# A change to a kernel

A Trainium2 kernel in raw Bass. Each change is traced through the code before it is run; then its result is given, and at the end why.

## The inputs

From the reference program:

~~~python
kernel_name = 'mk_adaln_d1_jaxref_r8_3c0ce7'
~~~

The reference program's inputs, by name, type and shape:

~~~text
L0_attn_hidden_states: float32 [1, 2048, 256]
L0_attn_in_proj_w: float32 [1024, 256]
L0_attn_conv_w: float32 [512, 1, 4]
L0_attn_conv_b: float32 [512]
L0_attn_x_proj_w: float32 [160, 512]
L0_attn_dt_proj_w: float32 [512, 128]
L0_attn_dt_proj_b: float32 [512]
L0_attn_A_log: float32 [512, 16]
L0_attn_D: float32 [512]
L0_attn_out_proj_w: float32 [256, 512]
L0_ffn_gate_w: float32 [64, 256]
L0_ffn_gu_w: float32 [64, 128, 256]
L0_ffn_dp_w: float32 [64, 256, 64]
L0_ffn_sh_gate_w: float32 [64, 256]
L0_ffn_sh_up_w: float32 [64, 256]
L0_ffn_sh_down_w: float32 [256, 64]
L0_ffn_sh_gate1_w: float32 [1, 256]
L0_c: float32 [1, 256]
L0_wmod: float32 [256, 1536]
~~~

## The kernel

This version passes the check below. Parts that the changes do not touch are left out, as marked.

~~~python
from contextlib import ExitStack
import concourse.bass as bass
from concourse import mybir
P = 128
def adaln_mamba_moe(nc, x_in, in_proj, conv_w, conv_b, x_proj, dt_proj, dt_b, a_log, d_skip,
                    out_proj, router, pair_w, cond, wmod, out):
    fp32 = mybir.dt.float32
    bf16 = mybir.dt.bfloat16
    i32 = mybir.dt.int32
    ALU = mybir.AluOpType
    ACT = mybir.ActivationFunctionType
    AX = mybir.AxisListType
    L, H = x_in.shape
    KH = H // P
    DB = conv_b.shape[1]
    TAPS = conv_w.shape[2]
    N = a_log.shape[2]
    R = dt_proj.shape[0]
    E = router.shape[2] - 1
    PAIRS = pair_w.shape[0]
    T = 512
    CH = L // T
    TT = T // P
    EPS = 1e-5
    BODIES = 8
    SLOTS = 4
    HALVES = 2
# ... lines 28 to 37 left out
    ROUND = PIECES + DB
    FREE = 1
    ctx = ExitStack()
    with ctx:
        def sb(name, shape, dt=fp32):
            return ctx.enter_context(nc.sbuf_tensor(name, shape, dt))
        def sem(name):
            return ctx.enter_context(nc.semaphore(name))
# ... lines 46 to 48 left out
        w_xp = sb("w_xp", [P, DB, R + 2 * N])
        w_dt = sb("w_dt", [R, DB * P])
        b_dt = sb("b_dt", [P, DB])
        a_neg = sb("a_neg", [P, DB, N])
        d_sk = sb("d_sk", [P, DB])
        w_out = sb("w_out", [P, DB, H])
        w_rt = sb("w_rt", [P, KH, E + 1])
        ident = sb("ident", [P, P])
        zeros_bf = sb("zeros_bf", [P, T], bf16)
        c_col = sb("c_col", [P, KH])
        c_th = sb("c_th", [P, KH])
# ... lines 60 to 68 stand in the diff
        x_mid = [sb(f"x_mid{i}", [P, TT, H]) for i in range(2)]
        stats = sb("stats", [P, 2 * TT, 6])
        mean_var = sb("mean_var", [P, 2 * TT, 2])
# ... lines 72 to 78 left out
        z_gate = sb("z_gate", [P, DB, T])
        dt = [sb(f"dt{i}", [P, DB, T]) for i in range(2)]
        dtu = sb("dtu", [P, DB, T])
        y = sb("y", [P, DB, T])
        dt_low = sb("dt_low", [R, T])
# ... lines 84 to 90 stand in the diff
        states = sb("states", [P, HALVES, DB, T])
        prod = sb("prod", [P, 2, 2, T])
        carry = sb("carry", [P, DB, N])
        w_gu = sb("w_gu", [P, SLOTS, GU])
        w_down = sb("w_down", [P, SLOTS, H])
        w_rep = sb("w_rep", [P, SLOTS, T])
        d_diag = w_rep[:, :, 0:P]
# ... lines 98 to 102 left out
        o_fm = tmp_b[:, 0:KH, :]
# ... lines 104 to 112 left out
        bank = [ctx.enter_context(nc.psum_tensor(f"bank{i}", [P, T], fp32)) for i in range(8)]
        gate_ps, up_ps, out_ps = bank[0:2], bank[2], bank[4:6]
        b_ps = bank[3]
        b_ps_first = bank[5]
        def b_in_psum(p, i):
            return p == 0 or not (isinstance(i, int) and i == 0)
        def b_bank(p):
            return b_ps_first if p == 0 else b_ps
# ... lines 121 to 126 stand in the diff
            if in_seam(p, i, c, e):
                return bank[5] if p == 1 else bank[3]
            if p == 0:
                return bank[6 + e]
            return bank[1] if i == 0 and e == 0 else bank[6]
# ... lines 132 to 135 left out
        def piece_bank(index):
            if index < PIECES:
                b = (index - KH) % DB if index < KH + DB else index - KH - DB - 1
                return bank[(6, 7, 2, 3)[b]] if KH <= index < KH + DB or KH + DB < index < PIECES - 1 \
                    else bank[5 if index in (1, PIECES - 1) else 4]
            if index < ROUND + PIECES:
                return bank[4]
            return bank[4] if index % ROUND >= PIECES and index % 2 else bank[7]
# ... lines 144 to 148 left out
        logits_ps, w_ps = bank[3], bank[5]
        after_logits = logits_ps[:, 0:TT * (E + 1)].rearrange("p (t e) -> p t e", e=E + 1)
        e_val, sh_th = after_logits[:, :, 0:E], after_logits[:, :, E:E + 1]
# ... lines 152 to 157 stand in the diff
        dve_setup = sem("dve_setup")
        dve_setup_steps = sem("dve_setup_steps")
        silu_c_th = sem("silu_c_th")
        silu_c_rep = sem("silu_c_rep")
        mod_ready = sem("mod_ready")
        setup_done = sem("setup_done")
# ... lines 164 to 169 stand in the diff
        dve_post = sem("dve_post")
        xn_ready = sem("xn_ready")
        xn2_ready = sem("xn2_ready")
        xn2T_ready = sem("xn2T_ready")
        piece_ready = sem("piece_ready")
        piece_read = sem("piece_read")
# ... lines 176 to 182 left out
        u_th_ready = sem("u_th_ready")
        u_ready = sem("u_ready")
# ... lines 185 to 189 left out
        b_arrived = [sem(f"b_arrived{i}") for i in range(HALVES)]
        c_arrived = [sem(f"c_arrived{i}") for i in range(HALVES)]
        b_ps_ready = sem("b_ps_ready")
# ... lines 193 to 227 left out
            eng.wait_ge(signal, value)
            eng.sem_inc(waits_passed, 1)
        SA, CA, GA, SB, CB, GB = range(6)
        def col(j, k):
# ... lines 232 to 238 stand in the diff
            return slice(0, SH) if is_shared(j) else slice(0, P)
        def at_quarters(eng, p, quarter, piece):
            for k in range(QUARTERS):
                quarter(k // SLOTS, k % SLOTS)
                piece(k)
        @block.sync
# ... lines 245 to 264 stand in the diff
                    .then_inc(x_arrived, 16)
            def write_bc(c):
                sp.wait_ge(piece_read, KH + 2 if c == 0 else reads(c * ROUND + PIECES))
                sp.dma_start(bc_dram[c % 2], bc_low[:]).then_inc(bc_written, 16)
            def load_b(p, i, hf):
                before, body = (p - 1, BODIES - 1) if isinstance(i, int) and i == 0 else (p, i - 1)
                if before > 0 and b_in_psum(before, body):
                    wait_alone(sp, b_ps_ready, b_copies(before, body, hf))
                else:
                    wait_alone(sp, dbu_done[hf], (i + p * BODIES) * 2 + FREE)
                sp.dma_start(b_rep[:, hf, :], bc_dram[p % 2][bass.ds(i * HALVES + hf, 1), :].to_broadcast([P, T])) \
                    .then_inc(b_arrived[hf], 16)
            def load_c(p, i, hf):
                wait_alone(sp, prod_done[hf], (i + p * BODIES) * SLOTS + FREE)
                sp.dma_start(c_repl[:, hf, :],
                             bc_dram[p % 2][bass.ds(i * HALVES + hf + N, 1), :].to_broadcast([P, T])) \
                    .then_inc(c_arrived[hf], 16)
            def load_gate_up(m, j, s):
                if not isinstance(j, int) or j >= SLOTS:
                    sp.wait_ge(up_ready, j - SLOTS + m * PAIRS + 1)
                elif m > 0:
                    sp.wait_ge(up_ready, m * PAIRS - (SLOTS - j) % SLOTS)
                else:
                    sp.wait_ge(conv_ready, 2 * DB)
                sp.dma_start(w_gu[:, s, :], pair_w[bass.ds(j, 1), :, 0:GU].rearrange("a p n -> (a p) n")) \
                    .then_inc(gu_arrived[s], 16)
            def load_down(m, j, s, before):
                wait_alone(sp, pair_done[s], m * LOADS[s] + before + FREE)
                sp.dma_start(w_down[:, s, :], pair_w[bass.ds(j, 1), :, GU:].rearrange("a p n -> (a p) n")) \
                    .then_inc(down_arrived[s], 16)
            def load_routing(m, j, s):
                for e in range(2):
                    sp.dma_start(w_rep[64 * e:64 * e + 64, s, :],
                                 w_dram[m % 2][bass.ds(j * 2 + e, 1), :].to_broadcast([64, T])) \
                        .then_inc(wrep_arrived[s], 16)
            def store(m):
                sp.wait_ge(out_ready, (m + 1) * (TT // 2))
# ... lines 302 to 314 stand in the diff
                    loaded = p > 0 and i == 0
                    if scan and c == 0 and not loaded:
                        load_b(p, i, 1)
                    elif scan and c == 2 and not (isinstance(i, int) and i == BODIES - 1):
                        load_b(p, i + 1, 0)
                    if moe and isinstance(i, int) and i == 1 and c == 0:
                        sp.wait_ge(w_written, 16 * (m + 1))
                        for j in range(SLOTS):
                            load_routing(m, j, j)
                    if scan and c % 2 == 0 and not loaded:
                        load_c(p, i, c // 2)
                    if moe and not (isinstance(i, int) and i <= 1):
# ... lines 327 to 348 left out
                if p + 1 < CH:
                    sp.wait_ge(bc_written, 16 * (p + 2))
# ... lines 351 to 360 left out
            sp.wait_ge(stored, 16 * CH + FREE)
            sp.wait_ge(w_written, 16 * CH)
            sp.wait_ge(bc_written, 16 * CH)
        @block.gpsimd
        def _(pool):
            for signal in prod_done + carry_saved:
                pool.sem_inc(signal, FREE)
            nc.gpsimd.memset(ident[:], 0.0).then_inc(ident_ready, 1)
            pool.wait_ge(ident_ready, 1)
            nc.gpsimd.affine_select(out=ident[:], in_=ident[:], compare_op=ALU.not_equal, fill=1.0, base=0,
                                    pattern=[[-1, P]], channel_multiplier=1).then_inc(ident_ready, 1)
            def make_dtu(p):
# ... lines 373 to 375 left out
                for half in range(1 if p == 0 else 0, 2):
                    blocks = slice(2 * half, 2 * half + 2)
                    pool.wait_ge(dt_ready, p * DB + 2 * half + 2)
                    nc.gpsimd.tensor_tensor(dtu[:, blocks, :], dt[p % 2][:, blocks, :], u[:, blocks, :],
                                            ALU.mult).then_inc(dtu_ready, 1)
            def quarter(p, i, c):
# ... lines 382 to 386 left out
                for e in range(2):
                    d = 2 * r + e
                    pool.wait_ge(scan_done, g * 2 * SLOTS + 2 * c + e + 1 + 2 * FREE)
                    nc.gpsimd.tensor_tensor(prod[:, r, e, :], states[:, hf, d, :], c_repl[:, hf, :],
                                            ALU.mult).then_inc(prod_done[hf], 1)
# ... lines 392 to 394 left out
                    if p > 0:
                        pool.wait_ge(y_started, p)
                        pool.wait_ge(prod_done[hf], g * SLOTS + d + 1 + FREE)
                        nc.gpsimd.tensor_tensor(y[:, d, :], y[:, d, :], prod[:, r, e, :],
                                                ALU.add).then_inc(acc_done, 1)
            def shared_inputs(i):
                pool.wait_ge(b_arrived[1], (i + 1) * 16)
                pool.wait_ge(scan_done, i * 2 * SLOTS + 2 * FREE)
                nc.gpsimd.tensor_tensor(d_bu_shared[:], dtu[:, 2:4, :],
                                        b_rep[:, 1:2, :].to_broadcast([P, 2, T]), ALU.mult) \
# ... lines 405 to 418 stand in the diff
                for c in range(SLOTS):
# ... lines 420 to 425 stand in the diff
                    for c in range(SLOTS):
# ... lines 427 to 434 stand in the diff
                    .then_inc(done, 1)
            def gate_piece(p, k):
                if 1 <= k < 1 + DB:
                    b = k - 1
                    index = p * ROUND + PIECES + b
                    if b == 0:
                        if p > 0:
                            sca.wait_ge(attn_ready, p * (TT // 2))
                    sca.wait_ge(piece_ready, index + 1)
                    nc.scalar.activation(tmp_c[:, b, :], piece_bank(index)[:], ACT.Tanh, scale=0.5) \
                        .then_inc(z_ready, 1)
            def pre_piece(c, k):
                first = c * ROUND
# ... lines 448 to 451 left out
                for b in range(DB):
                    _, tap_slot, _, tanh_slot, _ = conv_slots(c, b)
                    ps = piece_bank(first + KH + b)
                    if k == tanh_slot:
                        sca.wait_ge(conv_ready, c * DB + b + 1)
                        nc.scalar.activation(tmp_b[:, b, :], ps[:], ACT.Tanh).then_inc(u_th_ready, 1)
                for b in range(DB):
                    _, tap_slot, _, tanh_slot, _ = conv_slots(c, b)
                    ps = piece_bank(first + KH + b)
                    if k == tap_slot:
                        sca.wait_ge(piece_ready, first + KH + b + 1)
# ... lines 463 to 465 left out
                        nc.scalar.activation(ps[:], ps[:], ACT.Identity, bias=b_conv[:, b:b + 1],
                                             scale=w_conv[:, b, TAPS - 1:TAPS]).then_inc(tap_ready, 1)
                if 6 <= k < 6 + KH:
                    index = first + k - 6
                    sca.wait_ge(piece_ready, index + 1)
                    modulate(h_attn, piece_bank(index), CA, SA, k - 6, piece_read)
                elif k == 18:
                    index = first + KH + DB
                    sca.wait_ge(piece_ready, index + 1)
                    nc.scalar.activation(dt_low[:], piece_bank(index)[:], ACT.Copy).then_inc(piece_read, 1)
                elif 20 <= k < 20 + DB:
                    b = k - 20
                    index = first + KH + DB + 1 + b
                    sca.wait_ge(piece_ready, index + 1)
                    nc.scalar.activation(dt[c % 2][:, b, :], piece_bank(index)[:], ACT.Identity,
                                         bias=b_dt[:, b:b + 1]).then_inc(piece_read, 1)
                elif k == 25:
# ... lines 483 to 485 left out
                    sca.wait_ge(piece_ready, index + 1)
                    nc.scalar.activation(bc_low[:], piece_bank(index)[0:2 * N, :], ACT.Copy) \
                        .then_inc(piece_read, 1)
            def softplus(c):
                sca.wait_ge(piece_read, reads(c * ROUND + PIECES))
# ... lines 491 to 494 left out
            def start_y(p):
                sca.wait_ge(gated, p * DB)
                sca.wait_ge(u_ready, (p + 1) * DB)
                for b in range(DB):
                    last = nc.scalar.activation(y[:, b, :], u[:, b, :], ACT.Copy, scale=d_sk[:, b:b + 1])
                last.then_inc(y_started, 1)
            def decay(p, i, c, e):
                unit = (i + p * BODIES) * 2 * SLOTS + 2 * c + e
                d = 2 * (c % 2) + e
                sca.wait_ge(scan_done, unit - da_banks(p, i, c, e) + 1 + 2 * FREE)
                nc.scalar.activation(da_bank(p, i, c, e)[:], dt[p % 2][:, d, :], ACT.Exp,
# ... lines 506 to 512 stand in the diff
                nc.scalar.activation(b_bank(p)[:], b_rep[:, hf, :], ACT.Copy).then_inc(b_ps_ready, 1)
            def pair_tanh(m, j, q):
# ... lines 515 to 517 left out
                nc.scalar.activation(act[rows, q, :], gate_ps[q][rows, :], ACT.Tanh, scale=0.5).then_inc(th_ready, 1)
            def outputs(m):
                for k in range(KH):
                    sca.wait_ge(o_ready, m * KH + k + 1)
                    nc.scalar.activation(o_fm[:, k, :], out_ps[k][:], ACT.Copy,
                                         scale=gb_col[:, k:k + 1]).then_inc(ofm_ready, 1)
            def router(p, k):
# ... lines 525 to 531 left out
                elif k == 2:
# ... lines 533 to 538 left out
            def first_chunk():
                def take_conv(b):
                    ps = piece_bank(KH + b)
                    sca.wait_ge(piece_ready, KH + b + 1)
                    if b == 0:
                        sca.wait_ge(hist_saved, 1)
                    nc.scalar.activation(u_raw[:, b, TAPS - 1:], ps[:], ACT.Copy).then_inc(u_raw_ready, 1)
# ... lines 546 to 566 stand in the diff
                sca.wait_ge(piece_ready, KH + DB + 2)
                nc.scalar.activation(bc_low[:], piece_bank(PIECES - 1)[0:2 * N, :], ACT.Copy).then_inc(piece_read, 1)
                for b in range(DB):
                    sca.wait_ge(piece_ready, KH + DB + 2 + b + 1)
                    nc.scalar.activation(dt[0][:, b, :], piece_bank(KH + DB + 1 + b)[:], ACT.Softplus,
                                         bias=b_dt[:, b:b + 1]).then_inc(dt_ready, 1)
# ... lines 573 to 584 stand in the diff
                    return p + 1 < CH and k in (AHEAD if moe else AHEAD_FIRST)
                def quarter(i, c):
                    if scan and moe and i == 0:
                        if c == 0:
                            decay(p, 0, 2, 1)
                        elif c == 1:
                            decay(p, 0, 3, 0)
                            decay(p, 0, 3, 1)
                        elif c == 3:
                            first_decay(1, 0)
                        return
                    if scan and not (runs_ahead(i * SLOTS + c - 1) or moe and i == 1 and c == 0):
                        first_decay(i, c)
                    if moe and i > 0:
                        pair_tanh(m, (i - 1) * SLOTS + c, c % 2)
                    if scan:
                        decay(p, i, c, 1)
# ... lines 602 to 611 stand in the diff
                    sca.wait_ge(dt_ready, DB)
                at_quarters(sca, p, quarter, piece)
                late = list(range(PAIRS - LATE, PAIRS)) if moe else []
                for j in late[:1]:
                    pair_tanh(m, j, j % 2)
                if p + 1 < CH:
                    softplus(p + 1)
                    nc.scalar.activation(c_th[:], c_th[:], ACT.Exp)
                for j in late[1:3]:
                    pair_tanh(m, j, j % 2)
                if p + 1 < CH:
# ... lines 623 to 625 left out
                    start_y(p + 1)
                    decay(p + 1, 0, 0, 1)
# ... lines 628 to 633 stand in the diff
                        modulate(h_moe, bank[6 + k], CB, SB, k, moe_ready)
                if p + 1 < CH:
                    sca.wait_ge(moe_ready, p * KH + 1)
                    decay(p + 1, 0, 1, 1)
                    if moe:
                        sca.wait_ge(inter_ready, p * PAIRS + 1)
                    decay(p + 1, 0, 2, 0)
                if moe:
                    outputs(m)
        @block.vector
        def _(dve):
            v = nc.vector
            def steps(counted, base):
                count = [base]
                def step(ins):
                    ins.then_inc(counted, 1)
                    count[0] += 1
                def sync():
                    dve.wait_ge(counted, count[0])
                return step, sync
            step, sync = steps(dve_setup_steps, 0)
# ... lines 655 to 663 left out
            def norm_root(step, sync, first, end):
                cols = slice(first, end)
# ... lines 666 to 682 left out
            def norm_apply(dst, src, first, ready):
                for t in range(TT):
                    last = v.tensor_scalar(dst[:, t, :], src[:, t, :], mean_var[:, first + t, 0:1],
                                           rstd[:, first + t:first + t + 1], ALU.subtract, ALU.mult)
                last.then_inc(ready, 1)
            def setup():
# ... lines 689 to 693 left out
                step(v.memset(carry[:], 0.0))
                step(v.memset(u_raw[:, :, T:T + TAPS - 1], 0.0))
                step(v.memset(w_tok[:], 0.0))
                step(v.memset(ones[:], 1.0))
                dve.wait_ge(silu_c_th, 1)
                step(v.scalar_tensor_tensor(c_col[:], c_th[:], 1.0, c_col[:], ALU.add, ALU.mult))
                sync()
                step(v.tensor_scalar(c_col[:], c_col[:], 0.5, None, ALU.mult))
                sync()
                for k in range(KH):
                    last = v.tensor_scalar(c_rep[:, k, :], ones[:], c_col[:, k:k + 1], None, ALU.mult)
                last.then_inc(silu_c_rep, 1)
            def setup_attention():
                dve.wait_ge(mod_ready, 1)
                v.tensor_copy(mod_col[:, SA * KH:SA * KH + KH], gate_ps[0][:, SA * KH:SA * KH + KH])
# ... lines 709 to 740 stand in the diff
                if 1 <= k < 1 + DB:
                    b = k - 1
                    dve.wait_ge(z_ready, p * DB + b + 1)
                    v.scalar_tensor_tensor(z_gate[:, b, :], tmp_c[:, b, :], 1.0,
                                           piece_bank(p * ROUND + PIECES + b)[:], ALU.add, ALU.mult) \
                        .then_inc(z_read, 1)
            def pre_piece(c, k):
                for b in range(DB):
# ... lines 749 to 755 stand in the diff
                    _, _, conv_slot, _, u_slot = conv_slots(c, b)
                    ps = piece_bank(c * ROUND + KH + b)
                    if k == conv_slot and c != 1:
                        dve.wait_ge(tap_ready, c * DB + b + 1)
                        for tap in range(TAPS - 1):
                            ins = v.scalar_tensor_tensor(ps[:], u_raw[:, b, tap:tap + T], w_conv[:, b, tap:tap + 1],
                                                         ps[:], ALU.mult, ALU.add)
# ... lines 763 to 767 left out
            def inputs(p, i, c):
# ... lines 769 to 776 left out
                    return
                in_psum = b_in_psum(p, i)
# ... lines 779 to 785 stand in the diff
                v.tensor_tensor(d_bu[:, r], dtu[:, 2 * r:2 * r + 2, :],
                                b_row.to_broadcast([P, 2, T]), ALU.mult) \
                    .then_inc(dbu_done[hf], 1)
            def unit(p, i, c, e):
# ... lines 790 to 798 left out
                v.tensor_tensor_scan(states[:, hf, d, :], da_bank(p, i, c, e)[:], d_input[:, e, :],
                                     carry[:, d, bass.ds(i * HALVES + hf, 1)], ALU.mult, ALU.add) \
# ... lines 801 to 806 left out
            def pair_up(m, j, q):
# ... lines 808 to 811 left out
                v.tensor_tensor(gate_ps[q][rows, :], act[rows, q, :], up, ALU.mult).then_inc(product_ready, 1)
            def pair_weigh(m, j, s, arrivals):
# ... lines 814 to 819 left out
                v.tensor_tensor(inter[rows, q, :], gate_ps[q][rows, :], w_rep[rows, s, :], ALU.mult).then_inc(inter_ready, 1)
# ... lines 821 to 827 left out
            def gating(p):
# ... lines 829 to 833 left out
                for b in range(DB):
                    v.scalar_tensor_tensor(tmp_c[:, b, :], bank[b][:] if p == 0 else y[:, b, :], 0.5,
                                           z_gate[:, b, :], ALU.mult, ALU.mult).then_inc(gated, 1)
            def next_stats(c):
                dve.wait_ge(xn_ready, c)
                dve.wait_ge(x_arrived, (c + 1) * 16)
                norm_stats(post_step, post_sync, x_tok[c % 3], TT)
            def residual(p):
# ... lines 842 to 844 left out
                for k in range(TT // 2):
                    tiles = slice(2 * k, 2 * k + 2)
                    dve.wait_ge(attn_ready, p * (TT // 2) + k + 1)
                    v.tensor_tensor(x[:, tiles, :], bank[6 + k][:].rearrange("p (t h) -> p t h", h=H),
                                    x_tok[p % 3][:, tiles, :], ALU.add).then_inc(x_free, 1)
# ... lines 850 to 858 left out
            def router(p, k):
                if k == 0:
# ... lines 861 to 867 left out
                    v.tensor_scalar(neg_max[:], top8[:, :, 0], -1.0, None, ALU.mult).then_inc(negmax_ready, 1)
# ... lines 869 to 872 left out
                elif k == 1:
# ... lines 874 to 882 left out
                    for t in range(TT):
                        last = v.tensor_scalar(w_tok[:, t, 0:E], e_val[:, t, :], e_sum[:, t:t + 1], 0.5,
                                               ALU.mult, ALU.mult)
# ... lines 886 to 890 left out
            def first_chunk():
                def conv(b):
                    dve.wait_ge(tap_ready, b + 1)
                    ps = piece_bank(KH + b)
                    for tap in range(TAPS - 1):
                        ins = v.scalar_tensor_tensor(ps[:], u_raw[:, b, tap:tap + T], w_conv[:, b, tap:tap + 1],
                                                     ps[:], ALU.mult, ALU.add)
                        if tap < TAPS - 2:
                            pre_step(ins)
# ... lines 900 to 909 stand in the diff
                norm_stats(pre_step, pre_sync, x_tok[0], TT)
# ... lines 911 to 932 stand in the diff
                scan, moe = p < CH, p > 0
                m = p - 1
                def quarter(i, c):
                    pair = moe and not (isinstance(i, int) and i == 0)
# ... lines 937 to 942 stand in the diff
                        unit(p, i, c, 1)
                    elif not scan:
# ... lines 945 to 948 left out
                    elif i == 0:
# ... lines 950 to 952 left out
                        elif c < SLOTS - 1:
# ... lines 954 to 1012 left out
                if p + 2 < CH:
                    dve.wait_ge(piece_ready, (p + 1) * ROUND + KH)
                    norm_apply(x_norm_in, x_tok[(p + 2) % 3], TT, xn_ready)
            finish(CH - 1)
        @block.tensor
        def _(pe):
            mm = nc.tensor.matmul
            def setup():
                for signal in pair_done + summed:
                    pe.sem_inc(signal, FREE)
                pe.wait_ge(zeros_ready, 1)
# ... lines 1024 to 1043 stand in the diff
                last.then_inc(mod_ready, 1)
            def piece_free(index):
                done = index - pieces_in_flight(index)
# ... lines 1047 to 1049 left out
                if KH <= last < KH + DB:
                    pe.wait_ge(u_ready, c * DB + last - KH + 1)
                elif last >= PIECES:
                    pe.wait_ge(z_read, c * DB + last - PIECES + 1)
                else:
                    pe.wait_ge(piece_read, reads(done))
            def in_proj_piece(index, b):
# ... lines 1057 to 1060 left out
                last.then_inc(piece_ready, 1)
            def gate_piece(p, k):
                if k < DB:
                    in_proj_piece(p * ROUND + PIECES + k, DB + k)
            def pre_piece(c, k):
                first = c * ROUND
                if 5 <= k < 5 + KH:
# ... lines 1068 to 1070 left out
                    pe.wait_ge(xn_ready, c + 1)
# ... lines 1072 to 1074 left out
                    last.then_inc(piece_ready, 1)
                for b in range(DB):
                    if k == conv_slots(c, b)[0]:
                        if b == 0:
                            pe.wait_ge(piece_read, reads(first + KH))
# ... lines 1080 to 1088 left out
                if k in (17, 23):
# ... lines 1090 to 1092 left out
                    dst = piece_bank(index)[:] if k == 17 else piece_bank(index)[0:2 * N, :]
                    for b in range(DB):
                        pe.wait_ge(u_ready, c * DB + b + 1)
                        last = mm(dst, w_xp[:, b, rows], u[:, b, :], start=(b == 0), stop=(b == DB - 1))
                    last.then_inc(piece_ready, 1)
                elif 19 <= k < 19 + DB:
# ... lines 1099 to 1101 left out
                    pe.wait_ge(piece_read, reads(first + KH + DB + 1))
                    mm(piece_bank(index)[:], w_dt[:, b * P:(b + 1) * P], dt_low[:], start=True, stop=True) \
                        .then_inc(piece_ready, 1)
# ... lines 1105 to 1148 left out
            def sum_states(i, c):
                hf, r = c // 2, c % 2
                pe.wait_ge(prod_done[hf], i * SLOTS + 2 * r + 2 + FREE)
                for e in range(2):
                    last = mm(bank[2 * r + e][:], ident[:], prod[:, r, e, :], start=False, stop=False,
                              skip_group_check=True)
# ... lines 1155 to 1165 left out
            def attn_out(p):
                if p == 0:
                    pe.wait_ge(w_out_gated, 1)
# ... lines 1169 to 1193 left out
            def router(p, k):
# ... lines 1195 to 1204 left out
            def first_chunk():
                def project(b, rows, dst):
                    return mm(dst, w_xp[:, b, rows], u[:, b, :], start=(b == 0), stop=(b == DB - 1))
                for kh in range(KH):
                    pe.wait_ge(xn_ready, 1)
                    for t in range(TT):
                        last = nc.tensor.transpose(piece_bank(kh)[:, t * P:(t + 1) * P],
                                                   x_norm_in[:, t, kh * P:(kh + 1) * P], ident[:])
                    last.then_inc(piece_ready, 1)
                pe.wait_ge(piece_read, KH)
                pe.wait_ge(conv_in, 16 * 3)
                for b in range(DB):
                    for kh in range(KH):
                        last = mm(piece_bank(KH + b)[:], w_in[:, kh, b * P:(b + 1) * P], h_attn[:, kh, :],
# ... lines 1219 to 1225 stand in the diff
                    low_done = project(b, slice(0, R), low)
                    if b == DB - 1:
                        low_done.then_inc(piece_ready, 1)
# ... lines 1229 to 1248 stand in the diff
                def quarter(i, c):
                    if moe and not (isinstance(i, int) and i == 0):
                        t = (c + 1) % SLOTS
# ... lines 1252 to 1255 left out
                def piece(k):
                    if moe:
# ... lines 1258 to 1264 left out
                        router(m, k)
                        if k == 1:
                            keep_busy(w_ps, 6)
                        elif k == SLOTS:
                            pe.wait_ge(w_fm_ready, p)
                            if scan:
                                pe.wait_ge(z_read, (p + 1) * DB)
# ... lines 1272 to 1277 stand in the diff
                        gate_piece(p, k)
                    if p + 1 < CH:
                        pre_piece(p + 1, k - 1)
                at_quarters(pe, p, quarter, piece)
                if not moe:
                    sum_states(BODIES - 1, SLOTS - 1)
                    keep_busy(bank[4], 14)
                last = PAIRS - 1
                if moe:
# ... lines 1287 to 1290 left out
                if scan:
# ... lines 1292 to 1309 left out
def kernel(**inputs):
# ... lines 1311 to 1316 left out
    def cols(a):
# ... lines 1318 to 1320 left out
    E, I2, H = gu.shape
# ... lines 1322 to 1354 left out
~~~

## The check

Each version is built for the chip and then run in the instruction-level simulator with its race detector on. The run must end, and the outputs must be finite and agree with the reference within bounds. A version can fail by a data race, a semaphore race, a deadlock, NaN or inf, wrong values, a read of memory that it has not written, or a refusal by the build. The simulator fills memory that was never written with NaN and refuses most reads of bytes that still belong to an earlier tile.

## Change 1, to the kernel above

~~~diff
--- before.py
+++ after.py
@@ -60,9 +60,9 @@
         c_rep = sb("c_rep", [P, KH, P])
         ones = sb("ones", [P, P])
         mod_col = sb("mod_col", [P, 6 * KH])
-        ga_row = sb("ga_row", [P, 1, H])
-        gb_col = sb("gb_col", [P, KH])
-        gb_tmp = sb("gb_tmp", [P, KH])
+        g_row = sb("g_row", [P, 1, H + KH])
+        g_tmp = sb("g_tmp", [P, 1, H + KH])
+        gb_col = g_row[:, 0, H:H + KH]
         x_tok = [sb(f"x_tok{i}", [P, TT, H]) for i in range(3)]
         x_norm = sb("x_norm", [P, TT, H])
         x_norm_in = sb("x_norm_in", [P, TT, H])
@@ -84,7 +84,6 @@
         bc_low = sb("bc_low", [2 * N, T])
         tmp_b = sb("tmp_b", [P, DB, T])
         tmp_c = sb("tmp_c", [P, DB, T])
-        ga_tmp = z_gate[:, 0:1, 0:H]
         b_rep = sb("b_rep", [P, HALVES, T])
         c_repl = sb("c_repl", [P, HALVES, T])
         d_bu = sb("d_bu", [P, 2, 2, T])
@@ -121,6 +120,8 @@
         def b_copies(p, i, hf):
             before = 0 if p == 0 else BODIES + (p - 1) * (BODIES - 1) - 1
             return (before + i) * HALVES + hf + 1
+        def b_loads(g, hf):
+            return g + hf
         def in_seam(p, i, c, e):
             return p > 0 and i == 0 and (c, e) in ((0, 0), (0, 1), (1, 0))
         def da_bank(p, i, c, e):
@@ -152,6 +153,7 @@
         out_t_ps = (bank[0], bank[2])
         cond_in = sem("cond_in")
         conv_in = sem("conv_in")
+        a_in = sem("a_in")
         weights_in = sem("weights_in")
         waits_passed = sem("waits_passed")
         ident_ready = sem("ident_ready")
@@ -164,6 +166,7 @@
         w_out_gated = sem("w_out_gated")
         zeros_ready = sem("zeros_ready")
         a_ready = sem("a_ready")
+        skip_diag_ready = sem("skip_diag_ready")
         x_arrived = sem("x_arrived")
         x_free = sem("x_free")
         dve_pre = sem("dve_pre")
@@ -232,7 +235,7 @@
             return mod_col[:, j * KH + k:j * KH + k + 1]
         def wmod_sb(k):
             return (y, dtu)[k][:].rearrange("p d t -> p (d t)")[:, 0:6 * H]
-        NLOAD = 16 * (KH + 7)
+        NLOAD = 16 * (KH + 6)
         def is_shared(j):
             return isinstance(j, int) and j == PAIRS - 1
         def rows_of(j):
@@ -245,20 +248,14 @@
         def _(sp):
             sp.sem_inc(stored, FREE)
             sp.dma_start(c_col[:], cond).then_inc(cond_in, 16)
+            sp.dma_start(a_neg[:], a_log).then_inc(a_in, 16)
             sp.dma_start(x_tok[0][:], x_in[0:T, :].rearrange("(t p) h -> p t h", p=P)).then_inc(x_arrived, 16)
             for k in range(KH):
                 sp.dma_start(wmod_sb(k)[:, 0:2 * H], wmod[:, k, 0:2 * H]).then_inc(cond_in, 16)
             for dst, src in [(w_conv, conv_w), (b_conv, conv_b), (w_in, in_proj)]:
                 sp.dma_start(dst[:], src).then_inc(conv_in, 16)
-            for dst, src in [(w_xp, x_proj), (w_dt, dt_proj), (b_dt, dt_b), (a_neg, a_log), (d_sk, d_skip)]:
-                sp.dma_start(dst[:], src).then_inc(weights_in, 16)
-            for k in range(KH):
-                sp.dma_start(wmod_sb(k)[:, 2 * H:], wmod[:, k, 2 * H:]).then_inc(weights_in, 16)
-            for dst, src in [(w_out, out_proj), (w_rt, router)]:
-                sp.dma_start(dst[:], src).then_inc(weights_in, 16)
             def load_x(c):
-                if c >= 2:
-                    sp.wait_ge(x_arrived, c * 16)
+                sp.wait_ge(x_arrived, c * 16)
                 if c >= 3:
                     sp.wait_ge(x_free, (c - 2) * (TT // 2))
                 sp.dma_start(x_tok[c % 3][:], x_in[bass.ts(c, T), :].rearrange("(t p) h -> p t h", p=P)) \
@@ -302,13 +299,18 @@
                 sp.dma_start(out[bass.ts(m, T), :].rearrange("(t p) h -> p t h", p=P), x_mid[m % 2][:]) \
                     .then_inc(stored, 16)
             load_x(1)
+            for dst, src in [(w_xp, x_proj), (w_dt, dt_proj), (b_dt, dt_b), (d_sk, d_skip)]:
+                sp.dma_start(dst[:], src).then_inc(weights_in, 16)
+            for k in range(KH):
+                sp.dma_start(wmod_sb(k)[:, 2 * H:], wmod[:, k, 2 * H:]).then_inc(weights_in, 16)
+            for dst, src in [(w_out, out_proj), (w_rt, router)]:
+                sp.dma_start(dst[:], src).then_inc(weights_in, 16)
             write_bc(0)
             for p in range(CH + 1):
                 m = p - 1
                 scan, moe = p < CH, p > 0
                 if p == 0:
                     sp.wait_ge(bc_written, 16)
-                    load_b(0, 0, 0)
                 if p + 2 < CH:
                     load_x(p + 2)
                 def quarter(i, c):
@@ -405,14 +407,15 @@
                     .then_inc(dbu_shared, 1)
             pool.wait_ge(ident_ready, 2)
             pool.wait_ge(dve_setup, 1)
+            pool.wait_ge(xn_ready, 2)
+            pool.wait_ge(weights_in, NLOAD)
+            for b in range(DB):
+                nc.gpsimd.tensor_scalar(d_diag[:, b, :], ident[:], d_sk[:, b:b + 1], None, ALU.mult) \
+                    .then_inc(skip_diag_ready, 1)
             for b in range(DB):
                 for tap in range(TAPS - 1):
                     nc.gpsimd.tensor_scalar(conv_diag(b, tap), ident[:], w_conv[:, b, tap:tap + 1], None, ALU.mult) \
                         .then_inc(diag_ready, 1)
-            pool.wait_ge(setup_done, 1)
-            pool.wait_ge(weights_in, NLOAD)
-            nc.gpsimd.tensor_tensor(w_out[:], w_out[:], ga_row[:].to_broadcast([P, DB, H]), ALU.mult) \
-                .then_inc(w_out_gated, 1)
             make_dtu(0)
             pool.wait_ge(dtu_ready, 1)
             for i in range(BODIES):
@@ -420,6 +423,10 @@
                     if c == 1:
                         shared_inputs(i)
                     quarter(0, i, c)
+                    if i == 1 and c == SLOTS - 1:
+                        pool.wait_ge(setup_done, 1)
+                        nc.gpsimd.tensor_tensor(w_out[:], w_out[:], g_row[:, :, 0:H].to_broadcast([P, DB, H]),
+                                                ALU.mult).then_inc(w_out_gated, 1)
             for p in range(1, CH):
                 make_dtu(p)
                 for i in range(BODIES):
@@ -427,8 +434,12 @@
                         quarter(p, i, c)
         @block.scalar
         def _(sca):
+            sca.wait_ge(a_in, 16)
+            nc.scalar.activation(a_neg[:], a_neg[:], ACT.Exp).then_inc(a_ready, 1)
             sca.wait_ge(cond_in, 16 * (KH + 1))
             nc.scalar.activation(c_th[:], c_col[:], ACT.Tanh, scale=0.5).then_inc(silu_c_th, 1)
+            sca.wait_ge(silu_c_rep, 1)
+            nc.scalar.activation(c_th[:], c_th[:], ACT.Silu)
             sca.wait_ge(dve_setup, 1)
             def modulate(dst, ps, cj, sj, k, done):
                 nc.scalar.activation(dst[:, k, :], ps[:], ACT.Identity, bias=col(sj, k), scale=col(cj, k)) \
@@ -506,7 +517,7 @@
                                      scale=a_neg[:, d, bass.ds(i * HALVES + c // 2, 1)]).then_inc(da_ready, 1)
             def copy_b(p, i, hf):
                 g = i + p * BODIES
-                sca.wait_ge(b_arrived[hf], (g + 1) * 16)
+                sca.wait_ge(b_arrived[hf], b_loads(g, hf) * 16)
                 sca.wait_ge(dbu_done[1 - hf], (g + hf) * 2 + FREE)
                 if p > 0 and i == 1 and hf == 0:
                     sca.wait_ge(wtok_ready, p)
@@ -546,21 +557,20 @@
                     sca.wait_ge(u_raw_ready, b + 1)
                     nc.scalar.activation(ps[:], ps[:], ACT.Identity, bias=b_conv[:, b:b + 1],
                                          scale=w_conv[:, b, TAPS - 1:TAPS]).then_inc(tap_ready, 1)
-                def tanh_u(b):
+                def silu_u(b):
                     sca.wait_ge(conv_ready, b + 1)
-                    nc.scalar.activation(tmp_b[:, b, :], piece_bank(KH + b)[:], ACT.Tanh).then_inc(u_th_ready, 1)
+                    nc.scalar.activation(u[:, b, :], piece_bank(KH + b)[:], ACT.Silu, scale=2.0).then_inc(u_ready, 1)
                 for kh in range(KH):
                     sca.wait_ge(piece_ready, kh + 1)
                     modulate(h_attn, piece_bank(kh), CA, SA, kh, piece_read)
                 take_conv(0)
                 take_conv(1)
+                for b in range(2, DB):
+                    silu_u(b - 2)
+                    take_conv(b)
+                silu_u(DB - 2)
+                silu_u(DB - 1)
                 sca.wait_ge(weights_in, NLOAD)
-                nc.scalar.activation(a_neg[:], a_neg[:], ACT.Exp).then_inc(a_ready, 1)
-                for b in range(2, DB):
-                    tanh_u(b - 2)
-                    take_conv(b)
-                tanh_u(DB - 2)
-                tanh_u(DB - 1)
                 nc.scalar.activation(c_th[:], c_th[:], ACT.Softplus)
                 sca.wait_ge(piece_ready, KH + DB + 1)
                 nc.scalar.activation(dt_low[:], piece_bank(KH + DB)[:], ACT.Copy).then_inc(piece_read, 1)
@@ -573,12 +583,11 @@
                 sca.wait_ge(dt_ready, DB)
                 sca.sem_inc(piece_read, DB)
             first_chunk()
-            sca.wait_ge(setup_done, 1)
             for p in range(CH + 1):
                 scan, moe = p < CH, p > 0
                 m = p - 1
                 def first_decay(i, c):
-                    if c % 2 == 0 and b_in_psum(p, i):
+                    if c % 2 == 0 and b_in_psum(p, i) and (p > 0 or i > 0 or c > 0):
                         copy_b(p, i, c // 2)
                     decay(p, i, c, 0)
                 def runs_ahead(k):
@@ -602,10 +611,10 @@
                 def piece(k):
                     if scan and runs_ahead(k):
                         first_decay((k + 1) // SLOTS, (k + 1) % SLOTS)
+                    if scan:
+                        gate_piece(p, k)
                     if moe:
                         router(m, k)
-                    if scan:
-                        gate_piece(p, k)
                     if p + 1 < CH:
                         pre_piece(p + 1, k - 1)
                 if not moe:
@@ -628,6 +637,8 @@
                     decay(p + 1, 0, 1, 0)
                 for j in late[3:]:
                     pair_tanh(m, j, j % 2)
+                if p == 0:
+                    sca.wait_ge(setup_done, 1)
                 if scan:
                     for k in range(KH):
                         sca.wait_ge(xn2T_ready, p * KH + k + 1)
@@ -709,32 +720,25 @@
                 step(v.tensor_scalar(mod_col[:, CA * KH:CA * KH + KH], gate_ps[0][:, CA * KH:CA * KH + KH],
                                      1.0, None, ALU.add))
                 sync()
+                dve.wait_ge(a_ready, 1)
+                step(v.tensor_scalar(a_neg[:], a_neg[:], -1.0, None, ALU.mult))
                 dve.wait_ge(conv_in, 16 * 3)
                 step(v.tensor_scalar(w_conv[:], w_conv[:], 0.5, None, ALU.mult))
                 step(v.tensor_scalar(b_conv[:], b_conv[:], 0.5, None, ALU.mult))
                 sync()
                 dve.sem_inc(dve_setup, 1)
             def setup_rest():
-                dve.wait_ge(a_ready, 1)
-                dve.wait_ge(ident_ready, 2)
-                for b in range(DB):
-                    step(v.tensor_scalar(d_diag[:, b, :], ident[:], d_sk[:, b:b + 1], None, ALU.mult))
-                step(v.tensor_scalar(a_neg[:], a_neg[:], -1.0, None, ALU.mult))
                 dve.wait_ge(mod_ready, 2)
-                step(v.tensor_copy(mod_col[:, SB * KH:], gate_ps[0][:, SB * KH:6 * KH]))
-                step(v.tensor_copy(ga_row[:, 0, :], gate_ps[1][:, 0:H]))
+                raw = gate_ps[1][:, 0:H + KH].rearrange("p (a h) -> p a h", a=1)
+                cols = gate_ps[1][:, H + KH:H + 3 * KH]
+                step(v.tensor_scalar(g_tmp[:], raw, 0.0, 2.0, ALU.is_ge, ALU.mult))
+                step(v.scalar_tensor_tensor(g_row[:], raw, -1.0, raw, ALU.mult, ALU.max))
+                step(v.tensor_copy(mod_col[:, SB * KH:SB * KH + KH], cols[:, 0:KH]))
+                step(v.tensor_scalar(mod_col[:, CB * KH:CB * KH + KH], cols[:, KH:2 * KH], 1.0, None, ALU.add))
                 sync()
-                step(v.tensor_scalar(mod_col[:, CB * KH:CB * KH + KH], mod_col[:, CB * KH:CB * KH + KH],
-                                     1.0, None, ALU.add))
-                g_col = mod_col[:, GB * KH:GB * KH + KH]
-                for g, tmp, dst in ((ga_row[:], ga_tmp, ga_row[:]), (g_col, gb_tmp[:], gb_col[:])):
-                    step(v.tensor_scalar(tmp, g, 0.0, 2.0, ALU.is_ge, ALU.mult))
-                    sync()
-                    step(v.scalar_tensor_tensor(dst, g, -1.0, g, ALU.mult, ALU.max))
-                    sync()
-                    step(v.tensor_scalar(dst, dst, 0.25, None, ALU.max))
-                    sync()
-                    step(v.scalar_tensor_tensor(dst, tmp, -1.0, dst, ALU.add, ALU.mult))
+                step(v.tensor_scalar(g_row[:], g_row[:], 0.25, None, ALU.max))
+                sync()
+                step(v.scalar_tensor_tensor(g_row[:], g_tmp[:], -1.0, g_row[:], ALU.add, ALU.mult))
                 sync()
                 dve.sem_inc(setup_done, 1)
             def gate_piece(p, k):
@@ -749,7 +753,7 @@
                     _, _, conv_slot, _, u_slot = conv_slots(c, b)
                     ps = piece_bank(c * ROUND + KH + b)
                     if k == u_slot:
-                        dve.wait_ge(u_th_ready, c * DB + b + 1)
+                        dve.wait_ge(u_th_ready, (c - 1) * DB + b + 1)
                         v.scalar_tensor_tensor(u[:, b, :], tmp_b[:, b, :], 1.0, ps[:], ALU.add, ALU.mult) \
                             .then_inc(u_ready, 1)
                 for b in range(DB):
@@ -779,7 +783,7 @@
                 if r == 0 and in_psum:
                     dve.wait_ge(b_ps_ready, b_copies(p, i, hf))
                 elif r == 0:
-                    dve.wait_ge(b_arrived[hf], (g + 1) * 16)
+                    dve.wait_ge(b_arrived[hf], b_loads(g, hf) * 16)
                 b_row = b_bank(p)[:].rearrange("p (a t) -> p a t", a=1) if in_psum else b_rep[:, hf:hf + 1, :]
                 if p > 0 or i > 0 or c > 1:
                     dve.wait_ge(scan_done, g * 2 * SLOTS + 2 * c - 2 + 2 * FREE)
@@ -900,10 +904,6 @@
                             pre_sync()
                         else:
                             ins.then_inc(conv_ready, 1)
-                def silu(b):
-                    dve.wait_ge(u_th_ready, b + 1)
-                    v.scalar_tensor_tensor(u[:, b, :], tmp_b[:, b, :], 1.0, piece_bank(KH + b)[:], ALU.add, ALU.mult) \
-                        .then_inc(u_ready, 1)
                 dve.wait_ge(dve_setup_steps, 4)
                 v.tensor_copy(u_raw[:, :, 0:TAPS - 1], u_raw[:, :, T:T + TAPS - 1]).then_inc(hist_saved, 1)
                 dve.wait_ge(x_arrived, 16)
@@ -911,22 +911,17 @@
                 norm_root(pre_step, pre_sync, TT, 2 * TT)
                 norm_apply(x_norm_in, x_tok[0], TT, xn_ready)
                 setup_attention()
-                conv(0)
-                conv(1)
-                for b in range(2, DB):
-                    silu(b - 2)
-                    conv(b)
-                silu(DB - 2)
-                silu(DB - 1)
                 dve.wait_ge(xn_ready, 1)
                 dve.wait_ge(x_arrived, 2 * 16)
                 norm_stats(pre_step, pre_sync, x_tok[1], TT)
-                setup_rest()
                 norm_root(pre_step, pre_sync, TT, 2 * TT)
+                dve.wait_ge(piece_ready, KH)
+                norm_apply(x_norm_in, x_tok[1], TT, xn_ready)
+                for b in range(DB):
+                    conv(b)
+                dve.wait_ge(u_ready, 2)
                 dve.wait_ge(dt_ready, 2)
                 v.tensor_tensor(dtu[:, 0:2, :], dt[0][:, 0:2, :], u[:, 0:2, :], ALU.mult).then_inc(dtu_first, 1)
-                dve.wait_ge(piece_ready, KH)
-                norm_apply(x_norm_in, x_tok[1], TT, xn_ready)
             setup()
             first_chunk()
             for p in range(CH + 1):
@@ -937,6 +932,8 @@
                     j = (i - 1) * SLOTS + c
                     if not moe:
                         inputs(p, i, c)
+                        if i == 0 and c == 1:
+                            setup_rest()
                         if i > 0 or c > 0:
                             beside(i * SLOTS + c - 1)
                         unit(p, i, c, 0)
@@ -1024,20 +1021,21 @@
                 keep_busy(bank[7], 8)
                 pe.wait_ge(cond_in, 16 * (KH + 1))
                 pe.wait_ge(silu_c_rep, 1)
-                modulation(SA, GA).then_inc(mod_ready, 1)
+                modulation(gate_ps[0], SA, GA).then_inc(mod_ready, 1)
                 keep_busy(bank[7], 8)
                 pe.wait_ge(ident_ready, 2)
             def keep_busy(ps, count):
                 for _ in range(count):
                     mm(ps[:], zeros_bf[:, 0:P], zeros_bf[:], start=True, stop=True)
-            def modulation(first, end):
+            def modulation(dst, first, end):
                 for j in range(first * KH, end * KH):
                     for k in range(KH):
-                        last = mm(gate_ps[0][:, j:j + 1], wmod_sb(k)[:, j * P:(j + 1) * P], c_rep[:, k, 0:1],
-                                  start=(k == 0), stop=(k == KH - 1))
+                        last = mm(dst[:, j - first * KH:j - first * KH + 1], wmod_sb(k)[:, j * P:(j + 1) * P],
+                                  c_rep[:, k, 0:1], start=(k == 0), stop=(k == KH - 1))
                 return last
-            def modulation_rows():
-                modulation(GB, 6)
+            def modulation_rest():
+                modulation(gate_ps[1][:, H:], GB, 6)
+                modulation(gate_ps[1][:, H + 2 * KH:], CB, CB + 1)
                 for k in range(KH):
                     last = mm(gate_ps[1][:, 0:H], c_rep[:, k, :], wmod_sb(k)[:, GA * H:(GA + 1) * H],
                               start=(k == 0), stop=(k == KH - 1))
@@ -1219,7 +1217,6 @@
                                   start=(kh == 0), stop=(kh == KH - 1))
                     last.then_inc(piece_ready, 1)
                 pe.wait_ge(weights_in, NLOAD)
-                pe.wait_ge(dve_setup, 1)
                 low, bc = piece_bank(KH + DB)[:], piece_bank(PIECES - 1)[0:2 * N, :]
                 for b in range(DB):
                     pe.wait_ge(u_ready, b + 1)
@@ -1229,20 +1226,23 @@
                     bc_done = project(b, slice(R, R + 2 * N), bc)
                     if b == DB - 1:
                         bc_done.then_inc(piece_ready, 1)
-                    elif b < DB - 2:
-                        modulation(SB + b, SB + b + 1)
-                    else:
-                        modulation_rows()
+                modulation(gate_ps[1][:, H + KH:], SB, SB + 1)
                 pe.wait_ge(piece_read, KH + 1)
                 for b in range(DB):
                     mm(piece_bank(KH + DB + 1 + b)[:], w_dt[:, b * P:(b + 1) * P], dt_low[:], start=True, stop=True) \
                         .then_inc(piece_ready, 1)
+                pe.wait_ge(piece_read, KH + 2)
+                pe.wait_ge(dve_setup_steps, 4)
+                mm(b_bank(0)[:], ones[0:1, :], bc_low[0:1, :], start=True, stop=True).then_inc(b_ps_ready, 1)
+                modulation_rest()
             setup()
             first_chunk()
-            pe.wait_ge(setup_done, 1)
-            pe.wait_ge(piece_read, KH + 2 + DB)
-            for b in range(DB):
-                mm(bank[b][:], d_diag[:, b, :], u[:, b, :], start=True, stop=False, skip_group_check=True)
+            def open_first_sums():
+                pe.wait_ge(setup_done, 1)
+                pe.wait_ge(skip_diag_ready, DB)
+                pe.wait_ge(piece_read, KH + 2 + DB)
+                for b in range(DB):
+                    mm(bank[b][:], d_diag[:, b, :], u[:, b, :], start=True, stop=False, skip_group_check=True)
             for p in range(CH + 1):
                 scan, moe = p < CH, p > 0
                 m = p - 1
@@ -1272,6 +1272,8 @@
                             open_sums(out_ps)
                             if not scan:
                                 keep_busy(bank[7], 14)
+                    if not moe and k == 1:
+                        open_first_sums()
                     if not moe and k > 0:
                         sum_states((k - 1) // SLOTS, (k - 1) % SLOTS)
                     if scan:
~~~

### Trace

1. The diff, in order.
- `g_row`, `g_tmp` [P,1,H+KH] replace `ga_row`, `gb_tmp`, and `gb_col` becomes a view; `ga_tmp` is dropped.
- `b_loads(g, hf)` is new, as are semaphores `a_in` and `skip_diag_ready`. `NLOAD` becomes 16*(KH+6).
- SP: `a_log` loads early, the remaining weights load after `load_x(1)`, and `load_b(0,0,0)` goes.
- Pool: builds `d_diag`; the `setup_done` wait moves from before `make_dtu(0)` to the end of body 1.
- ACT: `Exp` on `a_neg` early, a table-warming `Silu` on `c_th`, `silu_u` writes `u`, a `setup_done` wait moves late, and gate pieces come before the router.
- DVE: `a_neg` negation moves to `setup_attention`; `setup_rest` is rewritten and moved to quarter (0,1); the first chunk is reordered.
- PE: the modulation goes partly to bank 1, `modulation_rest()` follows the dt pieces, a rank-1 matmul broadcasts B into bank 5, and `open_first_sums` moves to k == 1.

2. Load counts. The four weights, KH parts of wmod, and two further weights make KH+6 DMAs, which equals `NLOAD`/16. `a_neg` has its own semaphore with one DMA. Both totals can be reached.

3. `a_neg`. ACT waits `a_in` 16, writes Exp and increments `a_ready`. DVE waits `a_ready` 1, multiplies by -1 as a counted step, syncs, then runs `dve.sem_inc(dve_setup, 1)`. Does `decay` read it too early now that `sca.wait_ge(setup_done, 1)` is gone before the loop? ACT has `sca.wait_ge(dve_setup, 1)` ahead of all of it, so the negated value is visible.

4. First-chunk `u`. The old value was (tanh(ps)+1)*ps with halved weights, which equals 2ps*sigmoid(2ps); the new one is Silu with scale=2.0. These are the same function. `u_ready` still receives DB increments, now from ACT. Chunk 1 waits for `u_th_ready` at (1-1)*DB+b+1 = b+1, and chunk 0 no longer increments it, so the count agrees. Could DVE's chunk-1 increments of `u_ready` mix with ACT's? They follow `u_th_ready`, which ACT raises after its own first-chunk work.

5. Progress of the first chunk. DVE does the second statistics, waits `piece_ready` KH, writes `x_norm_in` again, then the convolutions. PE's transposes need only `xn_ready` 1 and two free banks, so KH pieces arrive. ACT gives `tap_ready` 1 and 2, DVE convolves, and ACT runs `silu_u(0)` then `take_conv(2)`. No cycle appears. Pool's wait for `xn_ready` 2 is met by that same second `norm_apply`.

6. B arrivals. With `load_b(0,0,0)` removed, half 0 gets its first load at body 0, c == 2, for body 1: at g=1 `b_loads` is 1. Half 1 at g=0 gives 0+1=1, and at g=7 gives 8. Later rounds keep one load per body, so half 0 at g=8 has 8. PE's broadcast gives `b_ps_ready` 1, which equals `b_copies(0,0,0)`=1, and ACT skips that copy. ACT's next copy waits `dbu_done[0]` at 2+FREE, so its increment follows PE's. Bank 5 held the bc piece, but `pe.wait_ge(piece_read, KH + 2)` closes its reader; `ones` is covered by `dve_setup_steps` 4, the fourth of the printed memsets, if the unseen lines of `setup` add no step there.

7. Where do the inputs of the late modulation live? `wmod_sb(k)` is `(y, dtu)[k]` flattened, columns 0:6*H. A 512-column bank viewed as two tiles of H in `residual` gives H=256, so KH=2. Thus `wmod_sb(1)` occupies `dtu` columns 0:1536: GA (index 2) at 512:768, SB at 768:1024, CB at 1024:1280, GB at 1280:1536.

8. Who overwrites these bytes, and when? DVE ends `first_chunk` with `v.tensor_tensor(dtu[:, 0:2, :], ...)`, flat columns 0:1024. Its waits are `u_ready` 2 and `dt_ready` 2. In the old order `setup_rest()` stood before it, and its `dve.wait_ge(mod_ready, 2)` put the write behind every modulation matmul. That call now runs in quarter (0,1), after the write.

9. Does `dt_ready` 2 imply the modulation is over? PE issues the DB dt matmuls with their `piece_ready` increments, then waits `piece_read` KH+2, issues the broadcast, and only then `modulation_rest()`. Inside, k=1 reads `wmod_sb(1)[:, GA * H:(GA + 1) * H]`, that is `dtu` columns 512:768. ACT produces `dt_ready` 2 after `piece_ready` KH+DB+4, an increment PE made before issuing any of those matmuls. `piece_read` KH+2 concerns only `bc_low`. DVE's other waits (among them `conv_in`, `x_arrived`, `mod_ready` 1, `a_ready` 1, `tap_ready`, `piece_ready` KH, `u_ready` 2) are all earlier on PE's side. Nothing orders the GA read and DVE's write of the same columns.

10. Pool has the same exposure in the other half. `make_dtu(0)` writes `dtu[:, 2:4, :]`, columns 1024:2048, after `dt_ready` DB. Its former `setup_done` wait now comes only after body 1. CB and GB at 1024:1536 are read by `modulation_rest()`. Lines 373 to 375 are left out and could hold a wait for this writer; they cannot help DVE's write, which stands in fully printed lines.

11. Operands of the new `setup_rest`. `v.scalar_tensor_tensor(g_row[:], raw, -1.0, raw, ALU.mult, ALU.max)` takes both tensors from bank 1. The Trainium skill's PSUM page says a VectorE instruction may take one tensor input from PSUM at most, and the second reads as zeros without an error. On the chip that yields max(-g, 0), wrong for positive g. Whether the build refuses it or the simulator models it is not shown. This is a second fault, silent by that page.

12. The bank reuse by the skip terms. `open_first_sums` overwrites bank 1 after `setup_done`, so DVE's reads of `raw` and `cols` are over. `setup_rest` comes in quarter (0,1), needing only `mod_ready` 2, which PE gives before its loop; `sum_states` for quarter 0 follows at k=1. Pool's first two product slots are free, so no circular wait shows. `d_diag` is covered by `skip_diag_ready` DB.

13. Weighing. The counts and the new B path hold. The missing order between `modulation_rest()` on PE and DVE's first `dtu` write exists on every schedule as an unordered pair, and it lies in setup before any output. The double PSUM operand comes later in the run and might instead be refused at build, which printed lines do not establish. The forecast is a data race on `dtu`, with a build refusal as the main rival.

Verdict before the run: it fails with a data race (chance of passing: 7 in 100).

### Result

The version was refused by the build.

~~~text
AssertionError: scalar_tensor_tensor: in0 and in1 cannot both be in PSUM; an instruction reads at most one non-scalar input from PSUM (copy one to SBUF first)
  line 984, in _: at_quarters(dve, p, quarter, piece)
  line 245, in at_quarters: quarter(k // SLOTS, k % SLOTS)
  line 936, in quarter: setup_rest()
  line 735, in setup_rest: step(v.scalar_tensor_tensor(g_row[:], raw, -1.0, raw, ALU.mult, ALU.max))
~~~

## Trying a fix

Step 11 found it: at line 735 `raw`, a view of bank 1, is both `in0` and `in1`. One must come from SBUF, so `raw` is copied into `g_row` first. Steps 9 and 10 name unordered `dtu` writes; both writers get a wait for `mod_ready` 2.

~~~diff
--- before.py
+++ after.py
@@ -417,4 +417,5 @@
                     nc.gpsimd.tensor_scalar(conv_diag(b, tap), ident[:], w_conv[:, b, tap:tap + 1], None, ALU.mult) \
                         .then_inc(diag_ready, 1)
+            pool.wait_ge(mod_ready, 2)
             make_dtu(0)
             pool.wait_ge(dtu_ready, 1)
@@ -733,5 +734,7 @@
                 cols = gate_ps[1][:, H + KH:H + 3 * KH]
                 step(v.tensor_scalar(g_tmp[:], raw, 0.0, 2.0, ALU.is_ge, ALU.mult))
-                step(v.scalar_tensor_tensor(g_row[:], raw, -1.0, raw, ALU.mult, ALU.max))
+                step(v.tensor_copy(g_row[:], raw))
+                sync()
+                step(v.scalar_tensor_tensor(g_row[:], g_row[:], -1.0, g_row[:], ALU.mult, ALU.max))
                 step(v.tensor_copy(mod_col[:, SB * KH:SB * KH + KH], cols[:, 0:KH]))
                 step(v.tensor_scalar(mod_col[:, CB * KH:CB * KH + KH], cols[:, KH:2 * KH], 1.0, None, ALU.add))
@@ -921,4 +924,5 @@
                     conv(b)
                 dve.wait_ge(u_ready, 2)
+                dve.wait_ge(mod_ready, 2)
                 dve.wait_ge(dt_ready, 2)
                 v.tensor_tensor(dtu[:, 0:2, :], dt[0][:, 0:2, :], u[:, 0:2, :], ALU.mult).then_inc(dtu_first, 1)
~~~

The maximum now reads only SBUF, behind a `sync()`; the step counter takes the extra step by itself. PE gives `mod_ready` 2 before its loop and needs neither `dtu` write for it, so the two waits close the overlap without a cycle. The main risk is a further fault that the refusal hid: left-out lines may alias a buffer or depend on one of the removed `setup_done` waits. Chance of passing: 77 in 100.

The patched version passed the check.

The pass confirms that the build accepts `setup_rest` with operands in `g_row` and that the check meets no further fault in the patched version, which was not run on a chip. The patch cures the refusal. The two `mod_ready` waits were not run alone, so the pass does not prove their need; they give up the overlap of the first `dtu` products with `modulation_rest()`. Calling `modulation_rest()` before the dt matmuls could order them too.

## Why change 1 failed

The rule that decides is the limit of one non-scalar PSUM input per VectorE instruction, stated by the message and by the Trainium skill's PSUM page. Before the change, `v.tensor_copy` had moved the gate values to `ga_row` and `mod_col`, so the doubled operand `g` lay in SBUF. The change dropped those copies and kept the doubled operand.

On a chip. The build refuses this version, so no program exists and nothing reaches a chip.

The trace in hindsight. Step 11 quoted the right line and the right rule, then left open whether the build applies it. Step 13 ranked the race first because the doubled operand "comes later in the run". That was the wrong order of comparison: the check builds each version before simulating it, and it lists "a refusal by the build" among the ways to fail. Both inputs are seen to be in PSUM without any schedule.

No run shows the race of steps 8 to 10, because the refused version never reached the simulator. On the printed lines, DVE's write to `dtu[:, 0:2, :]` lacks a wait that covers the GA reads in `modulation_rest()`. For Pool's half the same is likely but not settled, because lines 373 to 375 are left out and could hold a wait. The patched version makes both writers wait for `mod_ready` 2, whose increment is on the last matmul of `modulation_rest()`.

To carry over. When a change makes a VectorE instruction read PSUM directly instead of an SBUF copy, check that at most one tensor input is in PSUM, counting the same view used twice as two. Rank such an operand fault, which the build can see, before any race that needs the simulator.
